# A change to a kernel

A Trainium2 kernel in raw Bass. Each change is traced through the code before it is run; then its result is given, and at the end why.

## The inputs

From the reference program:

~~~python
kernel_name = 'mk_decoder_postln_d1_seqx_r4_8301c0'
~~~

The reference program's inputs, by name, type and shape:

~~~text
x: float32 [2, 1024, 256]
ctx_1024: float32 [2, 77, 256]
mask_SxS2_bf1: bool [1024, 77]
L0_attn_w_qkv: float32 [256, 768]
L0_attn_w_proj: float32 [256, 256]
L0_xattn_Wq: float32 [256, 256]
L0_xattn_bq: float32 [256]
L0_xattn_Wk: float32 [256, 256]
L0_xattn_bk: float32 [256]
L0_xattn_Wv: float32 [256, 256]
L0_xattn_bv: float32 [256]
L0_xattn_Wo: float32 [256, 256]
L0_xattn_bo: float32 [256]
L0_ffn_w1_w: float32 [1024, 256]
L0_ffn_w1_s: float32 [1024]
L0_ffn_w2_w: float32 [1024, 256]
L0_ffn_w2_s: float32 [1024]
L0_ffn_h1_w: float32 [1024, 1024]
L0_ffn_h1_s: float32 [1024]
L0_ffn_h2_w: float32 [1024, 1024]
L0_ffn_h2_s: float32 [1024]
L0_ffn_w3_w: float32 [256, 1024]
L0_ffn_w3_s: float32 [256]
~~~

## The kernel

This version passes the check below. Parts that the changes do not touch are left out, as marked.

~~~python
from contextlib import ExitStack
import numpy as np
import concourse.bass as bass
from concourse import mybir
F32 = mybir.dt.float32
F32R = mybir.dt.float32r
BF16 = mybir.dt.bfloat16
U8 = mybir.dt.uint8
U32 = mybir.dt.uint32
I32 = mybir.dt.int32
ALU = mybir.AluOpType
ACT = mybir.ActivationFunctionType
AXX = mybir.AxisListType.X
P = 128
BATCH, T, D, H, HID, CTX = 2, 1024, 256, 16, 1024, 77
DH = D // H
NT = T // P
KD = D // P
KH = HID // P
NP = H // 2
NG = H // 4
SLOT = 64
MROW = 3 * DH
VW = DH + 1
VROW = H * VW + 16
CP = CTX + 1
CHUNK = 512
NC = T // CHUNK
SCALE = DH ** -0.5
EPS = 1e-5
NEG = -3.0e38
# ... lines 32 to 37 stand in the diff
UNITS = [(hh, qt, half) for qt in range(NT) for half in range(1 + qt // 4) for hh in (1, 0)]
NU = len(UNITS)
STEPS = [(g, c, kb) for g in range(NG) for c in range(NC) for kb in range(4 * c + 4)]
LAST = len(STEPS)
NS = LAST // NG
CHUNKS = [(g, c) for g, c, kb in STEPS if kb == 0]
CHUNK_END = [1 + max(s for s in range(LAST) if STEPS[s][:2] == gc) for gc in CHUNKS]
def on_diagonal(s):
    return STEPS[s][2] >= 4 * STEPS[s][1]
def pair_base(p):
    return NS * (p // 2) - (7 if p % 2 == 0 else 1)
def stage_step(p):
    return pair_base(p) - 13
def turn_step(p, i):
    return pair_base(p) - 12 + i
def max_step(p, u):
    return pair_base(p) - 8 + u // 4
def rows_step(p):
    return pair_base(p) - 2
def y_step(n):
    return CHUNK_END[n] + 1
FIRST_STEP = stage_step(0)
FINAL_STEP = y_step(2 * NG - 1)
def check_steps(n):
    first = max_step(NP - 1, NU - 1) + 1
    return first + n * (LAST - first) // PIECES
def norm_step(t):
    return (y_step(2 * NG - 2) if t < NT // 2 else FINAL_STEP - NT // 2) + 1 + t
S_END = norm_step(NT - 1) + 5
ROUNDS = []
for _s in range(FIRST_STEP, FINAL_STEP + 1):
    ROUNDS += [("turn", p, i) for p in range(NP) for i in range(4) if turn_step(p, i) == _s]
    ROUNDS += [("rows", p, 0) for p in range(NP) if rows_step(p) == _s]
    ROUNDS += [("y", n, 0) for n in range(2 * NG) if y_step(n) == _s]
    if _s == 0:
        EARLY = len(ROUNDS)
ROUND_AT = {r: n for n, r in enumerate(ROUNDS)}
XSTAGE, XTURN, XMAX, XROWS = 9, 8, 7, 6
XLAST = NC * NG
XROUNDS = []
for _s in range(-XSTAGE, XLAST + 2):
    XROUNDS += [("turn", _s + XTURN, i) for i in range(2) if 0 <= _s + XTURN < NP]
    XROUNDS += [("rows", _s + XROWS, 0)] if 0 <= _s + XROWS < NP else []
    XROUNDS += [("y", _s - 2, 0)] if 0 <= _s - 2 < XLAST else []
    if _s == 0:
        XEARLY = len(XROUNDS)
XROUND_AT = {r: n for n, r in enumerate(XROUNDS)}
XUNITS = [(0, 3), (3, 3), (6, 2)]
XSHARED = 3 * XMAX
XNORM = NG + 2
# ... lines 88 to 94 stand in the diff
    max_mm=NU * NP, max_red=NU * NP, max_op=3 * NP, score_mm=4 * LAST, exp_done=4 * LAST,
    select_done=4 * sum(on_diagonal(s) for s in range(LAST)), av_done=LAST, y_evac=2 * NG,
    yt_mm=2 * NT, yt_evac=2 * NT, proj_mm=2 * NT, ln_add=2 * NT, ln_stats=2 * NT, ln_aggr=2 * NT, ln_eps=2 * NT,
    ln_rstd=2 * NT, ln_done=2 * NT, xt_mm=2 * NT, xt_evac=2 * NT, q_mm=NT, q_add=NT, bo_add=NT, x_lo=NT,
    xstage_hi=NP, xstage_lo=NP, xround_mm=len(XROUNDS), xturn_evac=2 * NP, xrows_evac=NP, xy_norm=2 * XLAST,
    xmax_mm=3 * NP, xmax_red=3 * NP, xmax_op=2 * NP, xscore_mm=4 * XLAST, xexp_done=4 * XLAST,
    xmask_dve=2 * XLAST, xmask_pool=2 * XLAST, xav_done=XLAST, xy_evac=XLAST,
    o_mul=NT, o_add=NT, o_stats=NT, o_aggr=NT, o_eps=NT, o_rstd=NT, o_done=NT,
    f_mm=36 * NC, f_act=24 * NC, f_gate=KH * NC, f_hi=24 * NC, f_lo=24 * NC,
)
A_BANKS = (0, 1)
S_BANKS = (2, 3, 4, 5)
Y_BANK, R_BANK = 6, 7
QK_BANKS = ((2, 3), (0, 1))
V_BANKS = ((4, 5), (6, 7))
CTX_BANKS = ((0, 1), (6, 7))
SHARED = (6, 2)
XSHARED_BANKS = 6
F_BANKS = ((2, 3, 4, 5), (0, 1, 2, 3, 4, 5))
def norm_bank(k, what, t):
    if k == 0:
        if t < NT // 2:
            return {"yt": 0, "proj": 1, "xt": 0, "q": 1}[what]
        return {"yt": 0, "proj": 2, "xt": 4, "q": 6}[what] + t % 2
    return {"yt": 0, "proj": 1, "xt": 0}[what] + (6 if t >= NT // 2 else 0)
def norm_stages(k, s):
    first = [XNORM + t if k else norm_step(t) for t in range(NT)]
    lags = {"yt": 0, "proj": 1, "xt": 3} | ({} if k else {"q": 4})
    return [(what, t) for what, lag in lags.items() for t in range(NT) if first[t] + lag == s]
def bank_before(k, what, t):
    uses = [u for s in range(S_END) for u in norm_stages(k, s)]
    uses = [u for u in uses[:uses.index((what, t))] if norm_bank(k, *u) == norm_bank(k, what, t)]
    return uses[-1] if uses else None
GROUPS = [(c, layer, m) for c in range(NC)
          for layer, m in [(w, m) for m in range(KH) for w in ("w1", "w2")] + [("h1", m) for m in range(KH)]
          + [("h2", m) for m in range(KH)] + [("w3", i) for i in range(4)]]
PER_CHUNK = len(GROUPS) // NC
ALONE = 56
SLOTS = [("N", 0, s) for s in range(FFN_STEP, X_END)] + [("Q", 1, t) for t in range(NT + V_LAG)] + \
        [("S", 1, s) for s in range(FIRST_STEP, S_END)] + [("X", 1, s) for s in range(-XSTAGE, FFN_STEP)] + \
        [("N", 1, s) for s in range(FFN_STEP, X_END)] + [("F", 1, j) for j in range(ALONE)]
SLOT_AT = {slot: n for n, slot in enumerate(SLOTS)}
END_SLOT = len(SLOTS) + 4
PLAN = [
    (0, 0, ("w1", "w2"), ("N", 0, FFN_STEP), ("N", 0, X_END - 1)),
    (0, 0, ("h1",), ("Q", 1, 0), ("Q", 1, 5)),
    (0, 0, ("h2",), ("Q", 1, 6), ("Q", 1, 11)),
    (0, 0, ("w3",), ("Q", 1, 12), ("S", 1, -20)),
    (0, 1, ("w1", "w2"), ("S", 1, -19), ("S", 1, -16)),
    (0, 1, ("h1",), ("S", 1, -15), ("S", 1, -10)),
    (0, 1, ("h2",), ("S", 1, -9), ("S", 1, -4)),
    (0, 1, ("w3",), ("S", 1, -3), ("S", 1, -1)),
# ... lines 147 to 183 left out
def decoder_layer(nc, a):
    with ExitStack() as ctx:
        def sb(name, shape, dt):
            return ctx.enter_context(nc.sbuf_tensor(name, shape, dt))
        w_proj = sb("w_proj", [P, KD, D], F32)
        w_q = sb("w_q", [P, KD, D], F32)
        w_o = sb("w_o", [P, KD, D], F32)
        bias_q = sb("bias_q", [P, D], F32)
        bias_o = sb("bias_o", [P, D], F32)
        scale_w3 = sb("scale_w3", [P, D], F32)
        scales = sb("scales", [P, 4, KH], F32)
        ident = sb("ident", [P, P], F32)
        ident_bf = sb("ident_bf", [P, P], BF16)
        causal_bf = sb("causal_bf", [P, CHUNK], BF16)
# ... lines 198 to 211 left out
        var_eps = [sb(n, [P, 2, 1], F32) for n in ("ln_var", "o_var")]
        rstd = [sb(n, [P, 2, 1], F32) for n in ("ln_rstd", "o_rstd")]
        tok0 = sb("tok0", [P, NT, D], F32)
        late = (nc.sbuf_base + 31) // 32 * 32
        tok = [tok0, nc.alloc_sbuf_tensor_at("tok1", [P, NT, D], F32, offset=late)]
        w_qkv = nc.alloc_sbuf_tensor_at("w_qkv", [P, KD, 3 * D], F32, offset=late)
        cos_t = nc.alloc_sbuf_tensor_at("cos_t", [P, NT, DH], F32, offset=late + 6144)
        sin_t = nc.alloc_sbuf_tensor_at("sin_t", [P, NT, DH], F32, offset=late + 6656)
        ARENA = 93184
        arena = [late + 8192, late + 8192 + ARENA]
        def at(q, name, shape, dt, offset):
            return nc.alloc_sbuf_tensor_at(f"{name}_s{q}", shape, dt, offset=arena[q] + offset)
        def both(name, shape, dt, offset):
            return [at(q, name, shape, dt, offset) for q in range(BATCH)]
        O_V, O_QK, O_STAGE, O_T = 0, 9216, 25600, 33792
        O_P = O_T + QKBUF * 8192
        O_Y = O_P + 16384
        v_sb = both("v_sb", [P, NT, VROW], F32, O_V)
        qk_tok = both("qk_tok", [P, 2, NP, NT, 2 * DH], F32, O_QK)
        x_tok = both("x_tok", [P, NT, D], F32, O_T + 3 * 8192)
        stage = [[at(q, f"stage_{n}", [P, NT * 2, 4, DH], F32R, O_STAGE + 4096 * i) for i, n in enumerate("qk")] for q in range(BATCH)]
        turned = [[[at(q, f"{n}_t{b}", [P, T], F32R, O_T + 8192 * b + 4096 * i) for i, n in enumerate("qk")]
                   for b in range(QKBUF)] for q in range(BATCH)]
        x_t = both("x_t", [P, KD, T], F32, O_T + 8192 * (QKBUF - 1))
        prob = [[at(q, f"prob{i}", [P, CHUNK], F32, O_P + 2048 * i) for i in range(8)] for q in range(BATCH)]
        y_sb = both("y_sb", [P, CHUNK], F32, O_Y)
        rope_a = [[at(q, f"rope_a{i}", [P, CHUNK], F32, O_P + 2048 * i) for i in range(2)] for q in range(BATCH)]
        rope_b = [[at(q, f"rope_b{i}", [P, CHUNK], F32, O_P + 4096 + 2048 * i) for i in range(2)] for q in range(BATCH)]
        w_kv = both("w_kv", [P, 2, KD, D], F32, O_P + 8192)
        ctx_t = both("ctx_t", [P, KD, CTX], F32, O_P + 12288)
        kx_tok = both("kx_tok", [P, NP, 2, DH], F32, O_P + 13312)
        bias_kv = both("bias_kv", [P, 2, D], F32, O_P + 14336)
        y_t = [[at(q, f"y_t{i}", [P, KD, P], F32, O_T + 4 * 8192 + 1024 * i) for i in range(2)] for q in range(BATCH)]
        x1_t = [[at(q, f"x1_t{i}", [P, KD, P], F32, O_T + 4 * 8192 + 2048 + 1024 * i) for i in range(2)] for q in range(BATCH)]
        resid = [[at(q, f"resid{i}", [P, D], F32, O_T + 4 * 8192 + 4096 + 1024 * i) for i in range(2)] for q in range(BATCH)]
        qx_t = [[at(q, f"qx_t{i}", [P, T], F32R, O_T + 4096 * i if i < 6 else O_QK + 8192 + 4096 * (i - 6)) for i in range(NP)]
                for q in range(BATCH)]
        x_hl = [[at(q, f"x_{n}", [P, KD, T], F32R, 8192 * i) for i, n in enumerate(("hi", "lo"))] for q in range(BATCH)]
        resid_f = [[at(q, f"resid_f{i}", [P, D], F32, O_Y + 1024 * i) for i in range(2)] for q in range(BATCH)]
        xmask_u8 = at(0, "xmask_u8", [P, NT, CTX], U8, O_T)
        xmask_t_u8 = at(0, "xmask_t_u8", [CTX, T], U8, O_T + 4096)
        checked = at(1, "checked", [P, PIECES - 1, PW], F32, 0)
        low_bits = at(1, "low_bits", [P, PW], U32, ARENA - 4096)
        hid = [[[at(q, f"hid{b}_{n}", [P, KH, CHUNK], F32R, 25600 + 32768 * b + 16384 * i)
                 for i, n in enumerate(("hi", "lo"))] for b in range(2)] for q in range(BATCH)]
        act_raw = [[at(q, f"act_raw{i}", [P, CHUNK], F32, 16384 + 2048 * i) for i in range(3)] for q in range(BATCH)]
        silu_sb = both("silu_sb", [P, CHUNK], F32, 22528)
        ring_at = [O_T + 3 * 8192, O_T + 3 * 8192 + 4096, O_T + 2 * 8192, O_T + 2 * 8192 + 4096]
        ring = [at(1, f"ring{i}", [P, PW], F32, ring_at[i]) for i in range(RING)]
        ring_moved = {i: at(1, f"ring_moved{i}", [P, PW], F32, O_T + 4 * 8192 + 4096 * (i - 2)) for i in (2, 3)}
        home = [at(0, f"home{i}", [P, PW], F32, 4096 * i) for i in range(PIECES)]
        bank = [ctx.enter_context(nc.psum_tensor(f"bank{i}", [P, CHUNK], F32)) for i in range(8)]
        def sem(name):
            return ctx.enter_context(nc.semaphore(name))
        w_in, mask_in, scratch_in = sem("w_in"), sem("mask_in"), sem("scratch_in")
        w_qkv_in, rope_in, check_in, check_last_in = sem("w_qkv_in"), sem("rope_in"), sem("check_in"), sem("check_last_in")
        ring_in = [sem(f"ring_in{i}") for i in range(RING)]
        home_in = sem("home_in")
# ... lines 270 to 276 stand in the diff
            check_in=check_in, check_last_in=check_last_in, checked=checked, cos_t=cos_t, ctx_t=ctx_t, hid=hid, home=home,
            home_in=home_in, ident=ident, ident_bf=ident_bf, kx_t=kx_t, kx_tok=kx_tok, low_any=low_any, low_bits=low_bits,
            low_max=low_max, mask_in=mask_in, max_raw=max_raw, max_rows=max_rows, max_split=max_split, mean_var=mean_var,
            minus_half=minus_half, ones=ones, out_done=out_done, prob=prob, qk_tok=qk_tok, qx_t=qx_t, recip=recip,
            resid=resid, resid_f=resid_f, ring=ring, ring_moved=ring_moved, ring_in=ring_in, rope_a=rope_a, rope_b=rope_b, rope_in=rope_in, rstd=rstd,
            scale_w3=scale_w3, scales=scales, scratch_in=scratch_in, set_dve=set_dve, set_pool=set_pool, silu_sb=silu_sb,
            sin_t=sin_t, stage=stage, stats=stats, tok=tok, turned=turned, v_sb=v_sb, var_eps=var_eps, vx=vx, w_in=w_in,
            w_kv=w_kv, w_o=w_o, w_proj=w_proj, w_q=w_q, w_qkv=w_qkv, w_qkv_in=w_qkv_in, x1_t=x1_t, x_hl=x_hl, x_t=x_t,
            x_tok=x_tok, xmask_bias=xmask_bias, xmask_t=xmask_t, xmask_t_u8=xmask_t_u8, xmask_u8=xmask_u8, y_sb=y_sb, y_t=y_t)
        with nc.Block() as block:
            build_layer(block, L, S)
def build_layer(block, L, S):
    a = L["a"]
    bank, ident, tok, turned, stage, prob = (L[k] for k in ("bank", "ident", "tok", "turned", "stage", "prob"))
    x_t, qk_tok, x_tok, v_sb, y_sb, kx_t, vx = (L[k] for k in ("x_t", "qk_tok", "x_tok", "v_sb", "y_sb", "kx_t", "vx"))
    w_kv, ctx_t, kx_tok = L["w_kv"], L["ctx_t"], L["kx_tok"]
    max_raw, max_split, max_rows, recip = L["max_raw"], L["max_split"], L["max_rows"], L["recip"]
    y_t, x1_t, resid, resid_f, qx_t = L["y_t"], L["x1_t"], L["resid"], L["resid_f"], L["qx_t"]
    x_hl, hid, act_raw, silu_sb, scales = (L[k] for k in ("x_hl", "hid", "act_raw", "silu_sb", "scales"))
    ring, ring_moved, home, ring_in, home_in = (L[k] for k in ("ring", "ring_moved", "home", "ring_in", "home_in"))
    stats, mean_var, var_eps, rstd = L["stats"], L["mean_var"], L["var_eps"], L["rstd"]
    low_bits, low_max, low_any, checked = L["low_bits"], L["low_max"], L["low_any"], L["checked"]
    w_in, out_done, set_pool, set_dve = L["w_in"], L["out_done"], L["set_pool"], L["set_dve"]
    A_BANK, Y, R = [bank[i] for i in A_BANKS], bank[Y_BANK], bank[R_BANK]
    S_BANK = [bank[i] for i in S_BANKS]
    def wait(eng, q, name, n):
        eng.wait_ge(S[name], PER[name] * q + n)
    def first_sequence_done(eng):
        wait(eng, 0, "x_lo", NT)
    def round_bank(n, early):
        return Y if n < early and n % 2 else R
    def qkt(q, p, which):
        return turned[q][p % QKBUF][which]
    def unit_bank(q, n):
        return bank[n % SHARED[q]] if n < 2 * NU else A_BANK[n % 2]
    def x_unit_bank(n):
        return bank[n % XSHARED_BANKS] if n < XSHARED else A_BANK[n % 2]
    def v_window(v, h):
        return v[:, VW * h:VW * h + 32]
    def consumer(q, rounds, n, prefix):
        kind = rounds[n][0]
        count = sum(r[0] == kind for r in rounds[:n + 1])
        name = prefix + {"turn": "turn_evac", "rows": "rows_evac", "y": "y_norm"}[kind]
        return S[name], PER[name] * q + count * (2 if kind == "y" else 1)
    def f_bank(q, n):
        return bank[F_BANKS[q][n % len(F_BANKS[q])]]
    def ring_tile(r):
        return ring_moved[r % RING] if RING_MOVED[r] else ring[r % RING]
    def tile_w12(tile, m, i, k):
        return tile.rearrange("p (m i k n) -> p m i k n", m=2, i=2, k=KD)[:, m % 2, i, k]
    def tile_h(tile, k):
        return tile.rearrange("p (k n) -> p k n", k=KH)[:, k]
    def tile_w3(tile, k):
# ... lines 330 to 337 stand in the diff
                sp.dma_start(w_kv[q][:, i], a[n].rearrange("(k p) n -> p k n", p=P)).then_inc(S["ctx_in"], 16)
            for i, n in enumerate(("bk", "bv")):
                sp.dma_start(L["bias_kv"][q][:, i], a[n].rearrange("(o n) -> o n", o=1).to_broadcast([P, D])).then_inc(S["ctx_in"], 16)
        def move_rows(q, p):
            wait(sp, q, "rows_evac", p + 1)
            wait(sp, q, "turn_evac", 4 * p + 4)
            wait(sp, q, "max_mm", NU * (p + 1))
            for hh in range(2):
                for r in range(2):
                    q0 = 16 * hh + 8 * r
                    row = SLOT * hh + MROW + r
                    sp.dma_start(qkt(q, p, 0)[row:row + 1, :].bitcast(F32), max_rows[q0:q0 + 8, p % 2, :].bitcast(F32)).then_inc(S[f"rows_in{p % 2}"], 16)
        def attention(q, s):
            for p in range(NP):
                if rows_step(p) != s:
                    continue
                if p == 6:
                    wait(sp, q, "score_mm", 4 * NS * 2)
                    sp.dma_start(x_tok[q][:], a["x"][q].rearrange("(t p) n -> p t n", p=P)).then_inc(S["x_in"], 16)
                move_rows(q, p)
        def cross_attention(q, s):
            p = s + XROWS
            if not 0 <= p < NP:
                return
            wait(sp, q, "xrows_evac", p + 1)
            wait(sp, q, "xturn_evac", 2 * p + 2)
            wait(sp, q, "xmax_mm", 3 * (p + 1))
            for hh in range(2):
                for r in range(2):
                    q0 = 16 * hh + 8 * r
                    row = SLOT * hh + MROW + r
                    sp.dma_start(qx_t[q][p][row:row + 1, :].bitcast(F32), max_rows[q0:q0 + 8, p % 2, :].bitcast(F32)).then_inc(S[f"xrows_in{p % 2}"], 16)
        def fill_ring(r):
            if r >= RING:
                wait(sp, 0, "f_mm", RING_LAST[r - RING] + 1)
            if RING_MOVED[r]:
                wait(sp, 1, "v_mm", NT)
            sp.dma_start(ring_tile(r)[:], a["scratch"][r % PIECES]).then_inc(ring_in[r % RING], 16)
        def fill_home(n):
            if n == 0:
                wait(sp, 0, "f_mm", len(GROUPS))
            sp.dma_start(home[n][:], a["scratch"][n]).then_inc(home_in, 16)
# ... lines 380 to 392 stand in the diff
            sp.dma_start(L[name][:], a[name].rearrange("(k p) n -> p k n", p=P)).then_inc(w_in, 16)
        sp.dma_start(scales[:], a["scales"]).then_inc(w_in, 16)
        for i, j in ((0, 4), (4, 12), (12, 20), (20, PIECES)):
            sp.dma_start(a["scratch"][i:j], a["w_ffn"][i:j]).then_inc(L["scratch_in"], 16)
        for s in range(FIRST_STEP, S_END):
            if s == rows_step(2):
                sp.wait_ge(L["scratch_in"], 16 * 4)
                for i in range(0, PIECES - 1, 7):
                    sp.dma_start(checked[:, i:i + 7], a["scratch"][i:i + 7].rearrange("i p n -> p i n")).then_inc(L["check_in"], 16)
            attention(0, s)
# ... lines 403 to 409 stand in the diff
        for s in range(-XSTAGE, XLAST):
            cross_attention(0, s)
        for k, (stage_name, q, s) in enumerate(SLOTS):
            for r in RING_FILL[k]:
                fill_ring(r)
            if stage_name == "S":
                attention(1, s)
                if 4 <= s < 4 + PIECES:
                    fill_home(s - 4)
            if stage_name == "X":
                cross_attention(1, s)
            for i, n in F_FINISH[k - 1] if k else ():
                c, layer, m = GROUPS[n]
                store(i, 4 * c + m)
        for k in range(len(SLOTS), END_SLOT):
            for i, n in F_FINISH[k - 1]:
                c, layer, m = GROUPS[n]
                store(i, 4 * c + m)
        sp.wait_ge(out_done, 16 * NT * BATCH)
    @block.tensor
    def _(pe):
        mm = pe.matmul
        def project_qk(q, t):
            if t >= 2:
                wait(pe, q, "rope_mul", 3 * (t - 1))
            for k in range(KD):
                i = mm(bank[QK_BANKS[q][t % 2]][:], x_t[q][:, k, P * t:P * (t + 1)], L["w_qkv"][:, k, 0:2 * D], start=k == 0, stop=k == KD - 1)
            i.then_inc(S["qk_mm"], 1)
        def project_v(q, t):
            if t >= 2:
                wait(pe, q, "v_evac", t - 1)
            elif V_BANKS[q] == CTX_BANKS[q]:
                wait(pe, q, "ctx_evac", 2 * t + 2)
            for k in range(KD):
                i = mm(bank[V_BANKS[q][t % 2]][:, 0:D], x_t[q][:, k, P * t:P * (t + 1)], L["w_qkv"][:, k, 2 * D:3 * D], start=k == 0, stop=k == KD - 1)
            i.then_inc(S["v_mm"], 1)
        def project_ctx(q):
            wait(pe, q, "ctx_in", 80)
            for i in range(2):
                for k in range(KD):
                    m = mm(bank[CTX_BANKS[q][i]][0:CTX, 0:D], ctx_t[q][:, k], w_kv[q][:, i, k], start=k == 0, stop=k == KD - 1)
                m.then_inc(S["ctx_mm"], 1)
        def turn_ctx(q, j):
            if j == 0:
                wait(pe, q, "ctx_stage", 3)
            for i in range(4):
                p = 4 * j + i
                pair = stage[q][1][0:CTX, 2 * p:2 * p + 2].rearrange("p h a e -> p (h a e)").bitcast(F32)
                m = pe.transpose(bank[CTX_BANKS[q][j]][:, P * i:P * i + CTX], pair, ident[0:CTX, 0:CTX])
            m.then_inc(S["ctx_turn"], 1)
        def use_round(q, rounds, at, key, prefix):
            n, early = at[key], XEARLY if prefix else EARLY
# ... lines 462 to 469 left out
        def turn(q, p, i):
# ... lines 471 to 475 left out
            for j in range(4):
                t = 4 * (i % 2) + j
                m = pe.transpose(out[:, P * j:P * (j + 1)], st[:, 2 * t:2 * t + 2].rearrange("p h a e -> p (h a e)"), ident[:])
            m.then_inc(S["round_mm"], 1)
        def max_unit(q, p, u):
# ... lines 481 to 487 left out
            k0, k1 = CHUNK * half, min(CHUNK * (half + 1), P * (qt + 1))
            out, r = unit_bank(q, n), slice(SLOT * hh, SLOT * (hh + 1))
            mm(out[:, 0:k1 - k0], qkt(q, p, 0)[r, P * qt:P * (qt + 1)], qkt(q, p, 1)[r, k0:k1], start=True, stop=True).then_inc(S["max_mm"], 1)
        def rows(q, p):
# ... lines 492 to 494 left out
            pe.transpose(out[0:32, 0:P], src, ident[:]).then_inc(S["round_mm"], 1)
        def y_turn(q, n):
            wait(pe, q, "y_evac", n + 1)
            use_round(q, ROUNDS, ROUND_AT, ("y", n, 0), "")
            for i in range(4):
                m = pe.transpose(R[:, P * i:P * (i + 1)], y_sb[q][:, P * i:P * (i + 1)], ident[:])
            m.then_inc(S["round_mm"], 1)
        def score(q, s, j):
            g, c, kb = STEPS[s]
            if s % NS == 0 and j == 0:
                wait(pe, q, "rows_in0", 64 * (g + 1))
                wait(pe, q, "rows_in1", 64 * (g + 1))
# ... lines 507 to 513 left out
            p, r = 2 * g + j // 2, slice(SLOT * (j % 2), SLOT * (j % 2 + 1))
            mm(S_BANK[j][:, 0:CHUNK - q0], qkt(q, p, 1)[r, P * kb:P * (kb + 1)],
               qkt(q, p, 0)[r, CHUNK * c + q0:CHUNK * (c + 1)], start=True, stop=True).then_inc(S["score_mm"], 1)
        def values(q, s):
# ... lines 518 to 528 left out
            for j in range(4):
                m = mm(Y[32 * j:32 * (j + 1), q0:CHUNK], v_window(v_sb[q][:, kb], 4 * g + j),
                       prob[q][4 * (s % 2) + j][:, 0:CHUNK - q0], start=kb == 0, stop=kb == 4 * c + 3)
# ... lines 532 to 542 left out
        def y_to_features(q, k, t):
# ... lines 544 to 550 left out
            for i in range(KD):
                m = pe.transpose(out[:, P * i:P * (i + 1)], tok[q][:, t, P * i:P * (i + 1)], ident[:])
            m.then_inc(S["yt_mm"], 1)
        def project_out(q, k, t):
            wait(pe, q, "yt_evac", NT * k + t + 1)
            out = norm_out(q, k, "proj", t)
            for i in range(KD):
                m = mm(out[:, 0:D], y_t[q][t % 2][:, i], L["w_o" if k else "w_proj"][:, i], start=i == 0, stop=i == KD - 1)
            m.then_inc(S["proj_mm"], 1)
        def x_to_features(q, k, t):
            wait(pe, q, "ln_done", NT * k + t + 1)
            out = norm_out(q, k, "xt", t)
            for i in range(KD):
                m = pe.transpose(out[:, P * i:P * (i + 1)], tok[q][:, t, P * i:P * (i + 1)], ident[:])
            m.then_inc(S["xt_mm"], 1)
        def project_q(q, t):
            wait(pe, q, "xt_evac", t + 1)
            out = norm_out(q, 0, "q", t)
            if t == NT // 2:
                wait(pe, q, "y_evac", 2 * NG)
            for i in range(KD):
                m = mm(out[:, 0:D], x1_t[q][t % 2][:, i], L["w_q"][:, i], start=i == 0, stop=i == KD - 1)
# ... lines 573 to 583 left out
        def x_turn(q, p, i):
# ... lines 585 to 589 left out
            for j in range(4):
                t = 4 * i + j
                m = pe.transpose(out[:, P * j:P * (j + 1)], st[:, 2 * t:2 * t + 2].rearrange("p h a e -> p (h a e)"), ident[:])
# ... lines 593 to 608 left out
        def x_rows(q, p):
# ... lines 610 to 612 left out
            pe.transpose(out[0:32, 0:P], src, ident[:]).then_inc(S["xround_mm"], 1)
        def x_scores(q, s):
            c, g = divmod(s, NG)
            if c == 0:
                wait(pe, q, "xrows_in0", 64 * (g + 1))
                wait(pe, q, "xrows_in1", 64 * (g + 1))
            if s == 0:
                wait(pe, q, "xmax_red", XSHARED)
            for j in range(4):
# ... lines 622 to 624 left out
                r = slice(SLOT * hh, SLOT * (hh + 1))
                mm(S_BANK[j][0:CTX, :], kx_t[r, p, CP * hh:CP * hh + CTX],
                   qx_t[q][p][r, CHUNK * c:CHUNK * (c + 1)], start=True, stop=True).then_inc(S["xscore_mm"], 1)
        def x_values(q, s):
            g = s % NG
# ... lines 630 to 639 left out
        def x_y_turn(q, n):
            wait(pe, q, "xy_evac", n + 1)
            use_round(q, XROUNDS, XROUND_AT, ("y", n, 0), "x")
            for i in range(4):
                m = pe.transpose(R[:, P * i:P * (i + 1)], y_sb[q][:, P * i:P * (i + 1)], ident[:])
# ... lines 645 to 662 left out
        def f_product(q, n, i, exact):
            c, layer, m = GROUPS[n]
            out, last = f_bank(q, n), 3 if layer in ("w1", "w2") else 15
            k, part = i // 2, i % 2
# ... lines 667 to 677 left out
            if layer in ("w1", "w2"):
# ... lines 679 to 681 left out
                o = mm(out[:], view(tile_w12(f_weights(q, n, 0)[:], m, int(layer == "w2"), k), True),
                       view(x_hl[q][part][:, k, CHUNK * c:CHUNK * (c + 1)]), start=i == 0, stop=i == last)
            else:
                src = hid[q][int(layer == "h2")]
                if m == 0 and part == 0:
# ... lines 687 to 689 left out
                if layer == "w3":
                    o = mm(out[:, 0:D], view(src[part][:, k, P * m:P * (m + 1)]), view(tile_w3(f_weights(q, n, k // 4)[:], k), True),
                           start=i == 0, stop=i == last)
                else:
                    o = mm(out[:], view(tile_h(f_weights(q, n, 0)[:], k), True), view(src[part][:, k]), start=i == 0, stop=i == last)
# ... lines 695 to 701 left out
        def projections(q, t, slot=None, exact=True):
# ... lines 703 to 705 left out
            if t == 1:
                project_ctx(q)
            if t in (4, 5):
                turn_ctx(q, t - 4)
            if t >= V_LAG:
                project_v(q, t - V_LAG)
        def attention(q, s, slot=None, exact=True):
            if s == FIRST_STEP:
                wait(pe, q, "v_evac", NT)
                wait(pe, q, "rope_mul", 3 * NT)
                wait(pe, q, "ctx_evac", 4)
            units = [(p, u) for p in range(NP) for u in range(NU) if max_step(p, u) == s]
            for j in range(4):
                if 0 <= s < LAST:
                    score(q, s, j)
                for unit in units[j:j + 1]:
                    max_unit(q, *unit)
                for kind, i, k in ROUNDS:
                    if kind == "turn" and j == 1 and turn_step(i, k) == s:
                        turn(q, i, k)
                    if kind == "rows" and j == 1 and rows_step(i) == s:
                        rows(q, i)
                    if kind == "y" and j == 3 and y_step(i) == s:
                        y_turn(q, i)
            f_products(slot, exact)
            norm_products(q, 0, s, ("yt", "proj"))
            if 0 <= s - 1 < LAST:
                values(q, s - 1)
            norm_products(q, 0, s, ("xt", "q"))
        def cross_attention(q, s, slot=None, exact=True):
            if s == -XSTAGE:
                wait(pe, q, "q_add", NT)
            if 0 <= s + XTURN < NP:
                x_turn(q, s + XTURN, 0)
            if 0 <= s < XLAST:
                x_scores(q, s)
            if 0 <= s + XTURN < NP:
                x_turn(q, s + XTURN, 1)
            if 0 <= s + XMAX < NP:
                for u in range(3):
                    x_max(q, s + XMAX, u)
            if 0 <= s + XROWS < NP:
                x_rows(q, s + XROWS)
            f_products(slot, exact)
            if 0 <= s - 1 < XLAST:
                x_values(q, s - 1)
            if 0 <= s - 2 < XLAST:
                x_y_turn(q, s - 2)
            norm_products(q, 1, s, ("yt", "proj", "xt"))
        def from_the_branch(exact):
            for k, (stage_name, q, s) in enumerate(SLOTS):
# ... lines 757 to 763 stand in the diff
                if stage_name in ("X", "N"):
                    cross_attention(q, s, k, exact)
# ... lines 766 to 776 stand in the diff
        pe.wait_ge(S["check_op"], PIECES + 3)
        wait(pe, 0, "q_add", NT)
        mm(S_BANK[3][0:1, 0:1], low_max[:], L["ones"][:], start=True, stop=True).then_inc(S["flag_mm"], 1)
        for s in range(-XSTAGE, FFN_STEP):
            if s == -XMAX:
                pe.wait_ge(S["flag_set"], 1)
            cross_attention(0, s)
        with pe.register("low_bits_any") as found:
            pe.reg_load(found, low_any[0:1, 0:1])
            with pe.If_eq(found, 0):
                from_the_branch(exact=True)
            with pe.If_ne(found, 0):
                from_the_branch(exact=False)
    @block.scalar
    def _(act):
        def evac_round(q, rounds, at, key, prefix, out, name, rows=P, columns=CHUNK):
            wait(act, q, prefix + "round_mm", at[key] + 1)
            src = round_bank(at[key], XEARLY if prefix else EARLY)[0:rows, 0:columns]
            act.activation(out, src, ACT.Copy).then_inc(S[prefix + name], 1)
        def v_evac(q, t):
            wait(act, q, "v_mm", t + 1)
            if t == 0:
                wait(act, q, "filled", 3)
            act.activation(v_sb[q][:, t, 0:H * VW].rearrange("p (h w) -> p h w", w=VW)[:, :, 0:DH],
                           bank[V_BANKS[q][t % 2]][:, 0:D].rearrange("p (h e) -> p h e", e=DH), ACT.Copy).then_inc(S["v_evac"], 1)
        def ctx_evac(q, j):
            wait(act, q, "ctx_turn", j + 1)
            for hh in range(2):
                r = slice(SLOT * hh, SLOT * (hh + 1))
                act.activation(kx_t[r, 4 * j:4 * j + 4, CP * hh:CP * hh + CTX],
                               bank[CTX_BANKS[q][j]][r].rearrange("p (q k) -> p q k", k=P)[:, :, 0:CTX], ACT.Copy).then_inc(S["ctx_evac"], 1)
        def turn_evac(q, p, i):
            if p >= QKBUF:
                wait(act, q, "score_mm", 4 * NS * ((p - QKBUF) // 2 + 1))
            c = CHUNK * (i % 2)
            evac_round(q, ROUNDS, ROUND_AT, ("turn", p, i), "", qkt(q, p, i // 2)[:, c:c + CHUNK], "turn_evac")
        def rows_evac(q, p):
            if p >= 2:
                wait(act, q, f"rows_in{p % 2}", 64 * (p // 2))
            evac_round(q, ROUNDS, ROUND_AT, ("rows", p, 0), "", max_rows[:, p % 2], "rows_evac", 32, P)
        def exps(q, s, heads):
            g, c, kb = STEPS[s]
            n = CHUNK - max(0, kb - 4 * c) * P
            if s >= 2 and heads[0] == 0:
                wait(act, q, "av_done", s - 1)
            for j in heads:
                wait(act, q, "score_mm", 4 * s + j + 1)
                act.activation(prob[q][4 * (s % 2) + j][:, 0:n], S_BANK[j][:, 0:n], ACT.Exp, scale=SCALE).then_inc(S["exp_done"], 1)
        def yt_evac(q, k, t):
            n = NT * k + t
            wait(act, q, "yt_mm", n + 1)
            if n >= 2:
                wait(act, q, "proj_mm", n - 1)
            else:
                wait(act, q, "score_mm", 4 * NS * (NG - 1))
            act.activation(y_t[q][t % 2][:], bank[norm_bank(k, "yt", t)][:, 0:D].rearrange("p (k n) -> p k n", k=KD), ACT.Copy).then_inc(S["yt_evac"], 1)
        def xt_evac(q, k, t):
# ... lines 834 to 836 left out
            out = x_hl[q][0][:, :, P * t:P * (t + 1)] if k else x1_t[q][t % 2][:]
            act.activation(out, bank[norm_bank(k, "xt", t)][:, 0:D].rearrange("p (k n) -> p k n", k=KD), ACT.Copy).then_inc(S["xt_evac"], 1)
# ... lines 839 to 864 left out
        def projections(q, t):
            if t in (4, 5):
                ctx_evac(q, t - 4)
            if 0 <= t - V_LAG < NT:
                v_evac(q, t - V_LAG)
# ... lines 870 to 882 left out
        def cross_attention(q, s):
# ... lines 884 to 886 left out
            if 0 <= s + XTURN < NP:
                evac_round(q, XROUNDS, XROUND_AT, ("turn", s + XTURN, 0), "x", qx_t[q][s + XTURN][:, 0:CHUNK], "turn_evac")
            if 0 <= s < XLAST:
                x_exps(q, s)
            if 0 <= s + XTURN < NP:
                evac_round(q, XROUNDS, XROUND_AT, ("turn", s + XTURN, 1), "x", qx_t[q][s + XTURN][:, CHUNK:T], "turn_evac")
            if 0 <= s + XROWS < NP:
# ... lines 894 to 896 left out
                else:
                    wait(act, q, f"rows_in{p % 2}", 64 * NG)
# ... lines 899 to 904 left out
        for t in range(NT + V_LAG):
# ... lines 906 to 908 left out
        act.wait_ge(S["check_op"], PIECES + 3)
# ... lines 910 to 921 left out
    def _(dve):
        tt = dve.tensor_tensor
        def rope(q, t):
# ... lines 925 to 929 left out
            cos, sin = (L[n][:, t].unsqueeze(1).to_broadcast([P, 2 * H, DH]) for n in ("cos_t", "sin_t"))
            h = DH // 2
            tt(ra, x, cos, ALU.mult).then_inc(S["rope_mul"], 1)
            tt(rb[:, :, 0:h], x[:, :, h:DH], sin[:, :, 0:h], ALU.mult).then_inc(S["rope_mul"], 1)
            tt(rb[:, :, h:DH], x[:, :, 0:h], sin[:, :, h:DH], ALU.mult).then_inc(S["rope_mul"], 1)
        def ctx_add(q):
            wait(dve, q, "ctx_in", 80)
            wait(dve, q, "ctx_mm", 1)
            tt(kx_tok[q][0:CTX].rearrange("p a h e -> p (a h e)"), bank[CTX_BANKS[q][0]][0:CTX, 0:D], L["bias_kv"][q][0:CTX, 0], ALU.add).then_inc(S["ctx_add"], 1)
            wait(dve, q, "ctx_mm", 2)
            tt(vx[0:CTX, 0:H * VW].rearrange("p (h w) -> p h w", w=VW)[:, :, 0:DH],
               bank[CTX_BANKS[q][1]][0:CTX, 0:D].rearrange("p (h e) -> p h e", e=DH),
# ... lines 942 to 946 left out
            for i, part in enumerate((0, 2)):
                dve.tensor_copy(st[:, :, part], k).then_inc(S["ctx_stage"], 1)
# ... lines 949 to 965 left out
        def reduce_unit(q, p, u):
# ... lines 967 to 971 left out
            left = P * (qt + 1) - CHUNK * half
            out = unit_bank(q, n)
            dst = max_raw[:, p % 2, hh, half, qt:qt + 1]
            if left > CHUNK:
                dve.tensor_reduce(dst, out[:], AXX, ALU.max).then_inc(S["max_red"], 1)
            else:
                dve.tensor_tensor_reduce(out=out[:, 0:left], in0=out[:, 0:left], in1=L["causal_bf"][:, CHUNK - left:CHUNK],
# ... lines 979 to 996 left out
        def y_norm(q, n, x=""):
            at = XROUND_AT if x else ROUND_AT
            wait(dve, q, x + "round_mm", at[("y", n, 0)] + 1)
            g, c = (n % NG, n // NG) if x else CHUNKS[n]
            y = R[:].rearrange("p (i j e) -> p i j e", i=4, j=4)
# ... lines 1002 to 1008 left out
        def check_piece(n):
            if n == 0:
                dve.wait_ge(L["check_in"], 16 * 3)
            if n == PIECES - 1:
                dve.wait_ge(L["check_last_in"], 16)
            dve.wait_ge(S["check_op"], n + 1)
            tt(low_bits[:], low_bits[:], checked[:, n % (PIECES - 1)].bitcast(U32), ALU.bitwise_or).then_inc(S["check_op"], 1)
# ... lines 1016 to 1024 left out
        def residual(q, k, t):
# ... lines 1026 to 1031 left out
            else:
                wait(dve, q, "x_in", 16)
            tt(resid[q][t % 2][:], bank[norm_bank(k, "proj", t)][:, 0:D], x_tok[q][:, t], ALU.add).then_inc(S["ln_add"], 1)
            ln_stats(n, resid[q][t % 2][:])
        def q_add(q, t):
            wait(dve, q, "q_mm", t + 1)
            tt(qk_tok[q][:, 0, :, t], bank[norm_bank(0, "q", t)][:, 0:D].rearrange("p (a e) -> p a e", a=NP),
# ... lines 1039 to 1069 left out
        def x_mask(q, s):
            for j in range(2):
                wait(dve, q, "xexp_done", 4 * s + j + 1)
                pr = prob[q][4 * (s % 2) + j][0:CTX]
                tt(pr, pr, L["xmask_t"][0:CTX, CHUNK * (s // NG):CHUNK * (s // NG + 1)], ALU.mult).then_inc(S["xmask_dve"], 1)
        def input_lo(q, t):
            wait(dve, q, "xt_evac", NT + t + 1)
            sl = slice(P * t, P * (t + 1))
            tt(x_hl[q][1][:, :, sl], bank[norm_bank(1, "xt", t)][:, 0:D].rearrange("p (k n) -> p k n", k=KD),
               x_hl[q][0][:, :, sl].bitcast(F32), ALU.subtract).then_inc(S["x_lo"], 1)
# ... lines 1080 to 1107 left out
        def f_work(slot):
# ... lines 1109 to 1111 left out
            for q, n in F_AFTER[slot]:
# ... lines 1113 to 1128 left out
                if layer == "w3":
                    wait(dve, q, "f_mm", n + 1)
                    out_stats(q, 4 * c + m, f_bank(q, n)[:, 0:D])
# ... lines 1132 to 1136 left out
        def attention(q, s):
# ... lines 1138 to 1149 left out
            for n in range(2 * NG):
# ... lines 1151 to 1154 left out
            if q == 0 and s == LAST:
                dve.wait_ge(S["check_op"], PIECES + 1)
                dve.tensor_scalar(low_bits[:], low_bits[:], LOWBITS, None, ALU.bitwise_and).then_inc(S["check_op"], 1)
                dve.wait_ge(S["check_op"], PIECES + 2)
                dve.tensor_reduce(low_max[:], low_bits[:], AXX, ALU.max).then_inc(S["check_op"], 1)
# ... lines 1160 to 1174 left out
        dve.memset(L["xmask_bias"][:], 0.0).then_inc(set_dve, 1)
        dve.wait_ge(L["mask_in"], 32)
        dve.wait_ge(set_dve, 1)
        dve.tensor_scalar(L["xmask_bias"][:, :, 0:CTX], L["xmask_u8"][:], 1.0, -NEG, ALU.subtract, ALU.mult).then_inc(set_dve, 1)
        dve.tensor_copy(L["xmask_t"][0:CTX], L["xmask_t_u8"][:]).then_inc(set_dve, 1)
        dve.wait_ge(L["rope_in"], 16 * 2)
# ... lines 1181 to 1186 left out
        dve.wait_ge(S["flag_mm"], 1)
        dve.tensor_copy(low_any[:], S_BANK[3][0:1, 0:1]).then_inc(S["flag_set"], 1)
# ... lines 1189 to 1200 left out
    def _(pool):
# ... lines 1202 to 1264 left out
        def cross_attention(q, s):
# ... lines 1266 to 1270 left out
            if 0 <= s < XLAST:
                for j in range(2, 4):
                    wait(pool, q, "xexp_done", 4 * s + j + 1)
                    pr = prob[q][4 * (s % 2) + j][0:CTX]
                    pt(pr, pr, L["xmask_t"][0:CTX, CHUNK * (s // NG):CHUNK * (s // NG + 1)], ALU.mult).then_inc(S["xmask_pool"], 1)
            if 0 <= s - XNORM - 1 < NT:
                ln_rstd(2 * NT * q + NT + s - XNORM - 1)
        pool.memset(ident[:], 0.0).then_inc(set_pool, 1)
# ... lines 1279 to 1285 left out
        for m in (ident, L["ident_bf"]):
            pool.affine_select(out=m[:], in_=m[:], compare_op=ALU.not_equal, fill=1.0, base=0,
                               pattern=[[-1, P]], channel_multiplier=1).then_inc(set_pool, 1)
        last = L["causal_bf"][:, CHUNK - P:CHUNK]
# ... lines 1290 to 1292 left out
        pool.memset(low_bits[:], 0).then_inc(S["check_op"], 1)
# ... lines 1294 to 1298 left out
        pool.wait_ge(S["check_op"], PIECES + 3)
# ... lines 1300 to 1311 left out
def rope_tables():
# ... lines 1313 to 1315 left out
    cos = np.repeat(np.cos(freqs), 2, axis=-1).astype(np.float32)
    sin = np.repeat(np.sin(freqs), 2, axis=-1).astype(np.float32)
    sin[:, :half] *= -1
    return [np.ascontiguousarray(t.reshape(NT, P, DH).transpose(1, 0, 2)) for t in (cos, sin)]
def weight_tiles(g):
# ... lines 1321 to 1323 left out
    return np.concatenate([w12, *hidden, w3.reshape(2, 4, P, D).transpose(0, 2, 1, 3).reshape(2, P, PW)])
def kernel(**inputs):
# ... lines 1326 to 1328 left out
    cos, sin = rope_tables()
    mask = g["mask_SxS2_bf1"].view(np.uint8)
    arrays = {
        "x": g["x"], "x_t": g["x"].transpose(0, 2, 1), "ctx_t": g["ctx_1024"].transpose(0, 2, 1),
        "mask": mask, "mask_t": mask.T,
        "w_qkv": g["L0_attn_w_qkv"], "w_proj": g["L0_attn_w_proj"],
        "w_q": g["L0_xattn_Wq"].T, "w_k": g["L0_xattn_Wk"].T, "w_v": g["L0_xattn_Wv"].T, "w_o": g["L0_xattn_Wo"].T,
# ... lines 1336 to 1338 left out
        "cos": cos, "sin": sin,
# ... lines 1340 to 1347 left out
    aps["out"] = nc.dram_tensor("out_0", (BATCH, T, D), F32, kind="ExternalOutput").ap()
# ... lines 1349 to 1351 left out
~~~

## The check

Each version is built for the chip and then run in the instruction-level simulator with its race detector on. The run must end, and the outputs must be finite and agree with the reference within bounds. A version can fail by a data race, a semaphore race, a deadlock, NaN or inf, wrong values, a read of memory that it has not written, or a refusal by the build. The simulator fills memory that was never written with NaN and refuses most reads of bytes that still belong to an earlier tile.

## Change 1, to the kernel above

~~~diff
--- before.py
+++ after.py
@@ -32,6 +32,7 @@
 V_LAG = 5
 QKBUF = 5
 LOWBITS = 0xFFF
+WARM = 32
 PIECES = 22
 PW = 1024
 PIECE_W12, PIECE_H, PIECE_W3 = 0, (4, 12), 20
@@ -88,7 +89,7 @@
 FFN_STEP = XNORM + NT // 2 + 3
 X_END = XNORM + NT + 4
 PER = dict(
-    x_t_in=16, ctx_in=80, x_in=16, rows_in0=64 * NG, rows_in1=64 * NG, xrows_in0=64 * NG, xrows_in1=64 * NG,
+    x_t_in=32, ctx_in=80, x_in=16, rows_in0=64 * NG, rows_in1=64 * NG, xrows_in0=64 * NG, xrows_in1=64 * NG,
     filled=3, qk_mm=NT, v_mm=NT, rope_mul=3 * NT, rope_add=NT, v_evac=NT,
     ctx_mm=2, ctx_add=2, ctx_stage=3, ctx_turn=2, ctx_evac=4,
     stage_hi=2 * NP, stage_lo=2 * NP, round_mm=len(ROUNDS), turn_evac=4 * NP, rows_evac=NP, y_norm=4 * NG,
@@ -270,7 +271,7 @@
         set_pool, set_dve = sem("set_pool"), sem("set_dve")
         out_done = sem("out_done")
         S = {n: sem(n) for n in PER}
-        for n in "check_op flag_mm flag_set".split():
+        for n in "check_op flag_mm flag_set warm_mm".split():
             S[n] = sem(n)
         L = dict(
             a=a, act_raw=act_raw, bank=bank, bias_kv=bias_kv, bias_o=bias_o, bias_q=bias_q, causal_bf=causal_bf,
@@ -330,8 +331,11 @@
         return tile.rearrange("p (k n) -> p k n", n=D)[:, k % 4]
     @block.sync
     def _(sp):
-        def load_tokens(q):
-            sp.dma_start(x_t[q][:], a["x_t"][q].rearrange("(k p) t -> p k t", p=P)).then_inc(S["x_t_in"], 16)
+        def load_tokens(q, part):
+            tokens = slice(CHUNK * part, CHUNK * (part + 1))
+            sp.dma_start(x_t[q][:, :, tokens], a["x_t"][q].rearrange("(k p) t -> p k t", p=P)[:, :, tokens]).then_inc(S["x_t_in"], 16)
+        def load_w_qkv(columns):
+            sp.dma_start(L["w_qkv"][:, :, columns], a["w_qkv"].rearrange("(k p) n -> p k n", p=P)[:, :, columns]).then_inc(L["w_qkv_in"], 16)
         def load_context(q):
             sp.dma_start(ctx_t[q][:], a["ctx_t"][q].rearrange("(k p) t -> p k t", p=P)).then_inc(S["ctx_in"], 16)
             for i, n in enumerate(("w_k", "w_v")):
@@ -380,13 +384,15 @@
         def store(q, t):
             wait(sp, q, "o_done", t + 1)
             sp.dma_start(a["out"][q].rearrange("(t p) n -> p t n", p=P)[:, t, :], tok[q][:, t, :]).then_inc(out_done, 16)
+        load_w_qkv(slice(0, 2 * D))
+        load_tokens(0, 0)
+        sp.dma_start(L["cos_t"][:], a["cos"]).then_inc(L["rope_in"], 16)
+        sp.dma_start(L["sin_t"][:], a["sin"]).then_inc(L["rope_in"], 16)
+        load_tokens(0, 1)
+        load_w_qkv(slice(2 * D, 3 * D))
+        load_context(0)
         sp.dma_start(L["xmask_u8"][:], a["mask"].rearrange("(t p) k -> p t k", p=P)).then_inc(L["mask_in"], 16)
         sp.dma_start(L["xmask_t_u8"][:], a["mask_t"]).then_inc(L["mask_in"], 16)
-        load_tokens(0)
-        sp.dma_start(L["w_qkv"][:], a["w_qkv"].rearrange("(k p) n -> p k n", p=P)).then_inc(L["w_qkv_in"], 16)
-        sp.dma_start(L["cos_t"][:], a["cos"]).then_inc(L["rope_in"], 16)
-        sp.dma_start(L["sin_t"][:], a["sin"]).then_inc(L["rope_in"], 16)
-        load_context(0)
         for dst, name in ((L["bias_q"], "bq"), (L["bias_o"], "bo"), (L["scale_w3"], "s3")):
             sp.dma_start(dst[:], a[name].rearrange("(o n) -> o n", o=1).to_broadcast([P, D])).then_inc(w_in, 16)
         for name in ("w_proj", "w_q", "w_o"):
@@ -403,7 +409,8 @@
         sp.wait_ge(S["check_op"], 2)
         sp.dma_start(checked[:, 0], a["scratch"][PIECES - 1]).then_inc(L["check_last_in"], 16)
         sp.wait_ge(S["check_op"], PIECES + 3)
-        load_tokens(1)
+        load_tokens(1, 0)
+        load_tokens(1, 1)
         load_context(1)
         for r in range(RING):
             fill_ring(r)
@@ -757,7 +764,7 @@
                 if stage_name == "Q":
                     if s == 0:
                         first_sequence_done(pe)
-                        wait(pe, 1, "x_t_in", 16)
+                        wait(pe, 1, "x_t_in", 32)
                     projections(q, s, k, exact)
                 if stage_name == "S":
                     attention(q, s, k, exact)
@@ -766,11 +773,18 @@
                 if stage_name == "F":
                     f_products(k, exact)
         pe.wait_ge(set_pool, 10)
-        pe.wait_ge(set_dve, 3)
+        for i in range(WARM):
+            m = pe.transpose(R[:, P * (i % 4):P * (i % 4 + 1)], ident[:], ident[:])
+        m.then_inc(S["warm_mm"], 1)
         wait(pe, 0, "x_t_in", 16)
         pe.wait_ge(L["w_qkv_in"], 16)
         for t in range(NT + V_LAG):
+            if t == NT // 2:
+                wait(pe, 0, "x_t_in", 32)
+            if t == V_LAG:
+                pe.wait_ge(L["w_qkv_in"], 32)
             projections(0, t)
+        pe.wait_ge(set_dve, 3)
         pe.wait_ge(w_in, 16 * 7)
         for s in range(FIRST_STEP, S_END):
             attention(0, s)
~~~

### Trace

1. The diff, hunk by hunk.
 - `WARM = 32` is a new constant.
 - `PER["x_t_in"]` goes from 16 to 32.
 - A new semaphore, `warm_mm`.
 - `load_tokens(q, part)` moves half of `x_t` (512 tokens) per DMA. The new `load_w_qkv(columns)` moves a column range of `w_qkv`.
 - The start of the `sync` queue is reordered: weights for q and k, tokens 0 to 511, cos, sin, tokens 512 to 1023, weights for v, context, then both masks.
 - For the second sequence, `load_tokens(1, 0)` and `load_tokens(1, 1)`.
 - The `Q` slot's wait becomes `wait(pe, 1, "x_t_in", 32)`.
 - On the tensor queue: 32 transposes into `R` (bank 7), waits for 16 before the loop, for 32 at `t == NT // 2` and `t == V_LAG`, and `set_dve` moved behind the projections.

2. Shapes and ranges. `x_t` is `[P, KD, T]` with KD 2 and T 1024. `x_t[q][:, :, tokens]` is `[128, 2, 512]`, and the DRAM side after `"(k p) t -> p k t"` and the same slice is `[128, 2, 512]`. `w_qkv` is `[128, 2, 768]`, and columns 0 to 511 and 512 to 767 match on both sides. Dim 0 steps partitions on the SBUF side, later dims stay inside the row. Together the halves cover every byte, so nothing stays unwritten.

3. Which values are read when? At t = 0 to 3, `project_qk` reads `x_t[..., 128t:128(t+1)]`, which ends at 512: part 0. At t = 4 it reads from 512: part 1, behind `wait(pe, 0, "x_t_in", 32)`. `project_v` runs from t = 5 and reads columns 512 to 767, behind `pe.wait_ge(L["w_qkv_in"], 32)`. At t = 12, the last trip, both full totals have long been reached. Taken as logical positions, the waits stand before the right reads.

4. Does a count of 16 mean that part 0 has landed? The queue issues `load_tokens(0, 0)` (+16 on `x_t_in`), cos, sin, `load_tokens(0, 1)` (+16 on the same semaphore). Between the two, `sync` has no wait at all: the five lines from `load_tokens(0, 0)` to `load_w_qkv(slice(2 * D, 3 * D))` are plain `dma_start` calls. So both are in flight together. The tensor queue waits for 16, with a maximum of 32 in flight.
 The Trainium skill's page "DMA: Bandwidth & Descriptors" states that each participating engine adds its own 1 as its share lands, that completion is not FIFO per issuing engine, and that two DMAs in flight on one semaphore can let a wait for the first pass on the second's early increments. It reports stale partitions seen from exactly that. Here 15 increments of part 0 and 1 of part 1 make 16 with 8 partitions of part 0 missing. Nothing closes this.

5. The same question for `w_qkv_in`. `load_w_qkv(slice(0, 2 * D))` and `load_w_qkv(slice(2 * D, 3 * D))` both add 16 to it, with no wait between. `pe.wait_ge(L["w_qkv_in"], 16)` precedes the first `project_qk`, so it too can be met by a mixture of the two. Before the change one DMA filled each semaphore, so the count of 16 had one meaning.

6. Is the intermediate wait a habit that other lines make safe? The other loads wait for their whole group: `ctx_in` 80 for five DMAs, `rope_in` 16 * 2, `mask_in` 32, `w_in` 16 * 7, `check_in` 16 * 3, with `check_last_in` as a separate semaphore for the late piece. `rows_in0` is waited on in steps of 64, but `rows_evac` on the scalar queue waits for `64 * (p // 2)` before the next pair's rows are evacuated, and `move_rows` waits for that evacuation; so two generations of one parity are never in flight together. No such gate stands between the two halves of the tokens or of the weights.

7. The second sequence. `wait(pe, 1, "x_t_in", 32)` is 32 + 32 = 64, the total of all four token DMAs, and `sync` issues the later two behind `check_op` at `PIECES + 3`. The wait `x_t_in >= 32` comes before the projections of sequence 0, so its increments come from sequence 0 only. Unambiguous here.

8. The warm-up. `pe.transpose(R[:, ...], ident[:], ident[:])` writes fp32 128 columns of bank 7 from fp32 SBUF, legal for the engine. `pe.wait_ge(set_pool, 10)` stands before it; the pool's count of increments is partly left out, but that wait guarded `ident` already. Who else uses bank 7 at this time? `QK_BANKS[0]` is (2, 3), (0, 1)'s and (4, 5)'s users are context and v of sequence 0. Bank 7's next use is a round in `attention`, written by the same tensor queue, whose matmuls complete in program order. The data is never read. `warm_mm` gets one increment and no wait, which blocks nobody.

9. The moved `set_dve` and the mask. `xmask_u8` lies at `O_T`, `xmask_t_u8` at `O_T + 4096`: the slots of `turned[0][0]`, written by `turn_evac`. That follows a tensor-queue `turn`, which now comes behind `pe.wait_ge(set_dve, 3)` placed before `attention(0, FIRST_STEP)`. Values 1 to 3 are the memset and the two conversions, so the masks have been read. `x_t` sits at `O_T + 8192 * 4`, clear of both masks. Printed projections read nothing that the vector queue's three set-up instructions make.

10. Deadlock? The vector queue waits for `mask_in` 32 before `rope_in`, and the mask DMAs now come after context, but no `sync` instruction ahead of them waits on anything. The projections may stall on the later rope work, then continue. No cycle appears.

11. Weighing. Steps 4 and 5 leave two waits for 16 that increments of two concurrent DMAs can meet. The structure holds on every schedule, since both DMAs are issued without a wait between them, and it is met at the tensor queue's first two load waits. The consequence could also be described as an unordered read of `x_t` or `w_qkv`, but the ambiguity of the wait itself is the nearer finding, while values may well come out right on the simulated timing. The forecast is a semaphore race on `x_t_in` or `w_qkv_in`.

Verdict before the run: it fails with a semaphore race (chance of passing: 8 in 100).

### Result

The version failed with a semaphore race.

~~~text
SemaphoreRace: PE (I-658) waits for semaphore $115 x_t_in >= 16, which can be met by SP (I-207) (incremented it to 16) and also by SP (I-210) (incremented it to 32): on hardware the wait may pass after either.
~~~

## Trying a fix

Step 4 found this fault: I-207 and I-210 are `load_tokens(0, 0)` and `load_tokens(0, 1)`, and PE's I-658 waits for `x_t_in >= 16`. Step 5 found its twin on `w_qkv_in`. Each part needs its own semaphore; a wait on `sync` would serialize the loads.

~~~diff
--- before.py
+++ after.py
@@ -90,5 +90,5 @@
 X_END = XNORM + NT + 4
 PER = dict(
-    x_t_in=32, ctx_in=80, x_in=16, rows_in0=64 * NG, rows_in1=64 * NG, xrows_in0=64 * NG, xrows_in1=64 * NG,
+    x_t_in=16, x_t_late_in=16, ctx_in=80, x_in=16, rows_in0=64 * NG, rows_in1=64 * NG, xrows_in0=64 * NG, xrows_in1=64 * NG,
     filled=3, qk_mm=NT, v_mm=NT, rope_mul=3 * NT, rope_add=NT, v_evac=NT,
     ctx_mm=2, ctx_add=2, ctx_stage=3, ctx_turn=2, ctx_evac=4,
@@ -272,5 +272,5 @@
         out_done = sem("out_done")
         S = {n: sem(n) for n in PER}
-        for n in "check_op flag_mm flag_set warm_mm".split():
+        for n in "check_op flag_mm flag_set warm_mm w_v_in".split():
             S[n] = sem(n)
         L = dict(
@@ -334,7 +334,7 @@
         def load_tokens(q, part):
             tokens = slice(CHUNK * part, CHUNK * (part + 1))
-            sp.dma_start(x_t[q][:, :, tokens], a["x_t"][q].rearrange("(k p) t -> p k t", p=P)[:, :, tokens]).then_inc(S["x_t_in"], 16)
-        def load_w_qkv(columns):
-            sp.dma_start(L["w_qkv"][:, :, columns], a["w_qkv"].rearrange("(k p) n -> p k n", p=P)[:, :, columns]).then_inc(L["w_qkv_in"], 16)
+            sp.dma_start(x_t[q][:, :, tokens], a["x_t"][q].rearrange("(k p) t -> p k t", p=P)[:, :, tokens]).then_inc(S["x_t_late_in" if part else "x_t_in"], 16)
+        def load_w_qkv(columns, landed):
+            sp.dma_start(L["w_qkv"][:, :, columns], a["w_qkv"].rearrange("(k p) n -> p k n", p=P)[:, :, columns]).then_inc(landed, 16)
         def load_context(q):
             sp.dma_start(ctx_t[q][:], a["ctx_t"][q].rearrange("(k p) t -> p k t", p=P)).then_inc(S["ctx_in"], 16)
@@ -385,10 +385,10 @@
             wait(sp, q, "o_done", t + 1)
             sp.dma_start(a["out"][q].rearrange("(t p) n -> p t n", p=P)[:, t, :], tok[q][:, t, :]).then_inc(out_done, 16)
-        load_w_qkv(slice(0, 2 * D))
+        load_w_qkv(slice(0, 2 * D), L["w_qkv_in"])
         load_tokens(0, 0)
         sp.dma_start(L["cos_t"][:], a["cos"]).then_inc(L["rope_in"], 16)
         sp.dma_start(L["sin_t"][:], a["sin"]).then_inc(L["rope_in"], 16)
         load_tokens(0, 1)
-        load_w_qkv(slice(2 * D, 3 * D))
+        load_w_qkv(slice(2 * D, 3 * D), S["w_v_in"])
         load_context(0)
         sp.dma_start(L["xmask_u8"][:], a["mask"].rearrange("(t p) k -> p t k", p=P)).then_inc(L["mask_in"], 16)
@@ -765,5 +765,6 @@
                     if s == 0:
                         first_sequence_done(pe)
-                        wait(pe, 1, "x_t_in", 32)
+                        wait(pe, 1, "x_t_in", 16)
+                        wait(pe, 1, "x_t_late_in", 16)
                     projections(q, s, k, exact)
                 if stage_name == "S":
@@ -781,7 +782,7 @@
         for t in range(NT + V_LAG):
             if t == NT // 2:
-                wait(pe, 0, "x_t_in", 32)
+                wait(pe, 0, "x_t_late_in", 16)
             if t == V_LAG:
-                pe.wait_ge(L["w_qkv_in"], 32)
+                pe.wait_ge(S["w_v_in"], 16)
             projections(0, t)
         pe.wait_ge(set_dve, 3)
~~~

For sequence 0 each of the four waits now counts one DMA. Sequence 1 waits for 32 on both token semaphores; its DMAs are issued only after `check_op` reaches `PIECES + 3`, behind sequence 0's loads. Two semaphores are added, which should fit. What remains is a second fault that the first hid, perhaps from the moved `set_dve` wait or from a left-out wait on a renamed half. That risk looks small. Chance of passing: 88 in 100.

The patched version passed the check.

The run confirms that the message is gone; the patched version was not run on a chip. The patch cures the fault: it adds no wait on `sync` and keeps the overlap, the warm-up and the moved `set_dve`. No instruction number is printed beside a line, but the counts in the message settle which loads I-207 and I-210 are: `load_tokens(0, 0)` brings `x_t_in` to 16 and `load_tokens(0, 1)` brings it to 32. The `w_v_in` split was not tested alone. Waiting for both halves before the loop would also mend it, but would give up the early start.

## Why change 1 failed

A wait that either of two unordered increments can meet is refused; the message gives that rule. Before the change, a single load filled `w_qkv_in`, and the second sequence's `load_tokens(1)` on `x_t_in` stood behind `check_op` at `PIECES + 3`. A chip could be harmed too, by the account of the Trainium skill's DMA page that step 4 cites: `project_qk` could read stale token columns.

The trace in hindsight. The forecast was right, decided by step 4. Step 5's second fault, on `w_qkv_in`, is not named by the message; the patched version separates it with `w_v_in`. Step 5 is false in "one DMA filled each semaphore": `x_t_in` had two over the run, `load_tokens(0)` and the later, gated `load_tokens(1)`. Step 7 is false in "comes before the projections of sequence 0": the wait for 32 stands inside the loop at t = 4, after four trips; its conclusion holds through the `check_op` gate. Step 6's "The other loads wait for their whole group" rests partly on unseen waits for `ring_in` and `home_in`; step 8's `set_pool` claim rests on left-out increments.

To carry over. When one DMA is split in two so that work can start on the first part, check that a wait for the first part's count cannot be met by increments of the second, still in flight on the same semaphore.
